# A change to a kernel

A Trainium2 kernel in Tile. Each change is traced through the code before it is run; then its result is given, and at the end why.

## The inputs

The reference program's inputs, by name, type and shape:

~~~text
x: float32 [4, 384, 32, 32]
L0_conv_x_proj_weight: float32 [4, 44, 384]
L0_conv_dt_projs_weight: float32 [4, 384, 12]
L0_conv_dt_projs_bias: float32 [4, 384]
L0_conv_A_logs: float32 [1536, 16]
L0_conv_Ds: float32 [1536]
L0_conv_ln_weight: float32 [384]
L0_conv_ln_bias: float32 [384]
L1_attn_qkv_w: float32 [384, 1152]
L1_attn_qkv_b: float32 [1152]
L1_attn_proj_w: float32 [384, 384]
L1_attn_proj_b: float32 [384]
L1_attn_gate: float32 [384]
L1_ffn_gate_w: float32 [384, 4]
L1_ffn_gate_b: float32 [4]
L1_ffn_w1: float32 [4, 384, 1536]
L1_ffn_b1: float32 [4, 1536]
L1_ffn_w2: float32 [4, 1536, 384]
L1_ffn_b2: float32 [4, 384]
~~~

## The kernel

This version passes the check below. Parts that the changes do not touch are left out, as marked.

~~~python
from contextlib import ExitStack
import numpy as np
import concourse.bass as bass
import concourse.tile as tile
from concourse import mybir
from concourse.bass import ts
from concourse.masks import make_identity
from concourse._compat import with_exitstack
F32 = mybir.dt.float32
AF = mybir.ActivationFunctionType
ALU = mybir.AluOpType
AX = mybir.AxisListType
PSUM = bass.MemoryType.PSUM
P = 128
B, D, HH, WW = 4, 384, 32, 32
L = HH * WW
T = D // P
HB = 512
NH = L // HB
KG, NS, R = 4, 16, 12
XR = R + 2 * NS
GROUPS = 32
GC = D // GROUPS
HEADS, HD, WIN = 6, 64, 64
JB = P // 32
NB = T * JB
SG = 4
NG = NS // SG
LQ = L // 4
KW = P + WIN
NE, HID = 4, 4 * D
CH = 768
NCH, HT = HID // CH, CH // P
NT = L // P
NEG = -1.0e30
def bcast(ap, n):
    return ap.unsqueeze(1).to_broadcast([ap.shape[0], n, ap.shape[1]])
def bcast_last(ap, n):
    return ap.unsqueeze(2).to_broadcast([ap.shape[0], ap.shape[1], n])
def flat(ap):
    return ap.rearrange("p a b -> p (a b)")
def colmajor(ap):
    return ap.rearrange("p (h w) -> p w h", w=WW)
@with_exitstack
def conv_attn_hybrid(
    ctx: ExitStack,
    tc: tile.TileContext,
    x, xw, dtw, dtb, alog, ds_, lnw, lnb,
    qkvw, qkb, vb, pw, pb, ag,
    gw, gb, w1, b1, w2, b2,
    out,
):
    nc = tc.nc
    const = ctx.enter_context(tc.tile_pool(name="const", bufs=1))
    dkeep = ctx.enter_context(tc.tile_pool(name="dkeep", bufs=1, space=bass.MemoryType.DRAM))
    t_dram = dkeep.tile([B, P, T, L], F32, name="t_dram")
    ident = const.tile([P, P], F32, name="ident")
    make_identity(nc, ident)
    mean_w = const.tile([P, P], F32, name="mean_w")
    nc.vector.memset(mean_w, 1.0 / D)
    eps = const.tile([P, 1], F32, name="eps")
    nc.vector.memset(eps, 1e-5)
    def layer_norm(ps_pool, src, c, sq, rs, dst):
        ps = ps_pool.tile([P, HB], F32, tag="ps", name="ps_mean")
        for t in range(T):
            nc.tensor.matmul(ps, mean_w, src[:, t, :], start=t == 0, stop=t == T - 1)
        nc.vector.tensor_tensor(c, src, bcast(ps, T), ALU.subtract)
        nc.gpsimd.tensor_tensor(sq, c, c, ALU.mult)
        ps = ps_pool.tile([P, HB], F32, tag="ps", name="ps_var")
        for t in range(T):
            nc.tensor.matmul(ps, mean_w, sq[:, t, :], start=t == 0, stop=t == T - 1)
        nc.scalar.activation(rs, ps, AF.Sqrt, bias=eps)
        nc.vector.reciprocal(rs, rs)
        nc.vector.tensor_tensor(dst, c, bcast(rs, T), ALU.mult)
    def token_norm(ps_pool, pool, b, dst):
        for h in range(NH):
            c = pool.tile([P, T, HB], F32, tag="ln_c", name="ln_c")
            sq = pool.tile([P, T, HB], F32, tag="ln_sq", name="ln_sq")
            rs = pool.tile([P, HB], F32, tag="ln_rs", name="ln_rs")
            layer_norm(ps_pool, t_sb[:, :, b, ts(h, HB)], c, sq, rs, dst[:, :, ts(h, HB)])
    with ExitStack() as l0:
        c0 = l0.enter_context(tc.tile_pool(name="c0", bufs=1))
        def const_load(src, shape, name):
            dst = c0.tile(shape, F32, name=name)
            nc.sync.dma_start(dst, src)
            return dst
        xw_sb = const_load(xw, [P, T, KG, XR], "xw_sb")
        dtw_sb = const_load(dtw, [R, KG, D], "dtw_sb")
        dtb_sb = const_load(dtb, [P, KG, T], "dtb_sb")
        al_sb = const_load(alog, [P, KG, T, NS], "al_sb")
        ds_sb = const_load(ds_, [P, KG, T], "ds_sb")
        lnw_sb = const_load(lnw, [P, T], "lnw_sb")
        lnb_sb = const_load(lnb, [P, T], "lnb_sb")
        dsum = c0.tile([P, T], F32, name="dsum")
        nc.vector.tensor_reduce(dsum, ds_sb.rearrange("p k t -> p t k"), AX.X, ALU.add)
        sel = c0.tile([P, JB, P], F32, name="sel_j")
        nc.gpsimd.memset(sel, 1.0)
        nc.gpsimd.affine_select(
            sel.rearrange("p j (s d) -> p j s d", s=SG), sel.rearrange("p j (s d) -> p j s d", s=SG),
            pattern=[[-32, JB], [0, SG], [-1, 32]], compare_op=ALU.is_equal, fill=0.0,
            base=0, channel_multiplier=1,
# ... lines 102 to 107 stand in the diff
            row = gm[:, t, :]
            nc.gpsimd.affine_select(
                row, row, pattern=[[-GC, GROUPS], [0, GC]], compare_op=ALU.is_ge,
                fill=0.0, base=P * t, channel_multiplier=1,
            )
            nc.gpsimd.affine_select(
                row, row, pattern=[[GC, GROUPS], [0, GC]], compare_op=ALU.is_ge,
# ... lines 115 to 125 stand in the diff
            ps = ps_s.tile([P, HB], F32, tag="ps", name="ps_al")
            pv = ps[:, : KG * T * NS]
            nc.tensor.matmul(
                pv, sel[:, j, :], al_sb.rearrange("p k t n -> p (k t n)"), start=True, stop=True
            )
            pv = pv.rearrange("p (k t g s) -> p k t g s", k=KG, t=T, g=NG)
            for s in range(SG):
                r = slice(32 * s, 32 * s + 32)
# ... lines 134 to 153 stand in the diff
                    nc.tensor.matmul(
# ... lines 155 to 162 stand in the diff
            ps = ps_s.tile([P, HB], F32, tag="ps", name="ps_gv")
            for m in range(T):
                for t in range(T):
                    nc.tensor.matmul(
# ... lines 167 to 183 stand in the diff
                    if k % 2:
                        rhs = colmajor(u[:, t, :])[:, ts(h, WW // NH), :]
                    else:
                        rhs = u[:, t, ts(h, HB)]
# ... lines 188 to 346 stand in the diff
        nc.scalar.dma_start(t_sb[:, :, b, :], t_dram[b])
    wts = ctx.enter_context(tc.tile_pool(name="wts", bufs=2))
    def expert_weights(e, c):
        w1_sb = wts.tile([P, T, CH], F32, tag="w1", name="w1_sb")
        w2_sb = wts.tile([P, HT, D], F32, tag="w2", name="w2_sb")
        nc.sync.dma_start(w1_sb, w1[e].rearrange("(t p) h -> p t h", p=P)[:, :, ts(c, CH)])
        nc.sync.dma_start(w2_sb, w2[e, ts(c, CH)].rearrange("(j p) d -> p j d", p=P))
        return w1_sb, w2_sb
    with ExitStack() as l1:
        c1 = l1.enter_context(tc.tile_pool(name="c1", bufs=1))
        seq = l1.enter_context(tc.tile_pool(name="seq", bufs=1))
        ln = l1.enter_context(tc.tile_pool(name="ln", bufs=1))
        sm = l1.enter_context(tc.tile_pool(name="sm", bufs=3))
        ps_m = l1.enter_context(tc.tile_pool(name="ps_m", bufs=2, space=PSUM))
        ps_a = l1.enter_context(tc.tile_pool(name="ps_a", bufs=2, space=PSUM))
        ps_t = l1.enter_context(tc.tile_pool(name="ps_t", bufs=1, space=PSUM))
        ps_o = l1.enter_context(tc.tile_pool(name="ps_o", bufs=1, space=PSUM))
        qkvw_sb = c1.tile([P, T, 3 * D], F32, name="qkvw_sb")
        nc.scalar.dma_start(qkvw_sb, qkvw.rearrange("(t p) o -> p t o", p=P))
        pw_sb = c1.tile([P, T, D], F32, name="pw_sb")
        nc.scalar.dma_start(pw_sb, pw.rearrange("(t p) o -> p t o", p=P))
        qkb_sb = c1.tile([P, 2 * T], F32, name="qkb_sb")
        nc.scalar.dma_start(qkb_sb, qkb)
        vb_sb = c1.tile([P, D], F32, name="vb_sb")
        nc.scalar.dma_start(vb_sb, vb.partition_broadcast(P))
        pb_sb = c1.tile([P, T], F32, name="pb_sb")
        nc.scalar.dma_start(pb_sb, pb)
        ag_sb = c1.tile([P, T], F32, name="ag_sb")
        nc.scalar.dma_start(ag_sb, ag)
        mask = c1.tile([P, 2, KW], F32, name="mask")
        nc.gpsimd.memset(mask, 0.0)
        for m in range(2):
            row = mask[:, m, :]
            nc.gpsimd.affine_select(
                row, row, pattern=[[-1, KW]], compare_op=ALU.is_ge, fill=NEG,
                base=WIN, channel_multiplier=1,
            )
            nc.gpsimd.affine_select(
                row, row, pattern=[[1, KW]], compare_op=ALU.is_ge, fill=NEG,
                base=0, channel_multiplier=-1,
            )
        nc.gpsimd.memset(mask[:, 1, :WIN], NEG)
        scale = 1.0 / float(np.sqrt(HD))
        expert = {0: expert_weights(0, 0)}
        for b in range(B):
            xn = seq.tile([P, T, L], F32, tag="xn", name="xn")
            token_norm(ps_m, ln, b, xn)
            q = seq.tile([P, T, L], F32, tag="q", name="q")
            k = seq.tile([P, T, WIN + L], F32, tag="k", name="k")
            nc.gpsimd.memset(k[:, :, :WIN], 0.0)
            for h in range(NH):
                for o in range(2 * T):
                    ps = ps_m.tile([P, HB], F32, tag="ps", name="ps_qk")
                    for t in range(T):
                        nc.tensor.matmul(
                            ps, qkvw_sb[:, t, ts(o, P)], xn[:, t, ts(h, HB)],
                            start=t == 0, stop=t == T - 1,
                        )
                    if o < T:
                        dst = q[:, o, ts(h, HB)]
                    else:
                        dst = k[:, o - T, WIN + h * HB : WIN + (h + 1) * HB]
                    nc.scalar.activation(dst, ps, AF.Identity, bias=qkb_sb[:, o : o + 1])
            v = seq.tile([P, NT + 1, D], F32, tag="v", name="v")
            nc.gpsimd.memset(v[:WIN, 0, :], 0.0)
            for a in range(NT + 1):
                lo, hi = max(0, a * P - WIN), min(L, a * P + P - WIN)
                p0 = lo - (a * P - WIN)
                p1 = p0 + hi - lo
                ps = ps_m.tile([P, HB], F32, tag="ps", name="ps_v")
                for t in range(T):
                    nc.tensor.matmul(
                        ps[p0:p1, :D], xn[:, t, lo:hi], qkvw_sb[:, t, 2 * D :],
                        start=t == 0, stop=t == T - 1,
                    )
                nc.vector.tensor_tensor(v[p0:p1, a, :], ps[p0:p1, :D], vb_sb[p0:p1, :], ALU.add)
            o_sb = seq.tile([P, T, L], F32, tag="o", name="o_sb")
            for qb in range(NT):
                for hp in range(T):
                    ps = ps_a.tile([P, 2, HB], F32, tag="ps", name="ps_s")
                    for j in range(2):
                        r = slice(j * HD, (j + 1) * HD)
                        nc.tensor.matmul(
                            ps[:, j, :KW], q[r, hp, ts(qb, P)], k[r, hp, qb * P : qb * P + KW],
# ... lines 431 to 433 left out
                    nc.vector.tensor_tensor(
                        s, ps[:, :, :KW], bcast(mask[:, 1 if qb == 0 else 0, :], 2), ALU.add
# ... lines 436 to 438 left out
                    nc.vector.tensor_scalar(mx, mx, -scale, None, ALU.mult)
                    sums = sm.tile([P, 2], F32, tag="sums", name="sums")
                    for j in range(2):
                        nc.scalar.activation(
                            s[:, j, :], s[:, j, :], AF.Exp, bias=mx[:, j : j + 1], scale=scale,
                            accum_out=sums[:, j : j + 1],
                        )
                    nc.vector.reciprocal(sums, sums)
                    nc.vector.tensor_tensor(s, s, bcast_last(sums, KW), ALU.mult)
                    pt = ps_t.tile([P, 2, 2, P], F32, tag="pt", name="pt")
                    for j in range(2):
                        nc.tensor.transpose(pt[:, 0, j, :], s[:, j, :P], ident)
                        nc.tensor.transpose(pt[:WIN, 1, j, :], s[:, j, P:], ident)
                    at = sm.tile([P, 2, 2, P], F32, tag="at", name="at")
                    nc.scalar.copy(at[:, 0], pt[:, 0])
                    nc.vector.tensor_copy(at[:WIN, 1], pt[:WIN, 1])
                    po = ps_o.tile([P, P], F32, tag="po", name="po")
                    for j in range(2):
                        r = slice(j * HD, (j + 1) * HD)
                        hc = slice((2 * hp + j) * HD, (2 * hp + j + 1) * HD)
                        nc.tensor.matmul(
                            po[r, :], v[:, qb, hc], at[:, 0, j, :], start=True, stop=False
                        )
                        nc.tensor.matmul(
                            po[r, :], v[:WIN, qb + 1, hc], at[:WIN, 1, j, :], start=False, stop=True
                        )
                    nc.scalar.activation(
                        o_sb[:, hp, ts(qb, P)], po, AF.Copy, scale=ag_sb[:, hp : hp + 1]
                    )
            for h in range(NH):
                for m in range(T):
                    ps = ps_m.tile([P, HB], F32, tag="ps", name="ps_p")
                    for t in range(T):
                        nc.tensor.matmul(
                            ps, pw_sb[:, t, ts(m, P)], o_sb[:, t, ts(h, HB)],
                            start=t == 0, stop=t == T - 1,
                        )
                    th = t_sb[:, m, b, ts(h, HB)]
                    nc.vector.scalar_tensor_tensor(th, ps, pb_sb[:, m : m + 1], th, ALU.add, ALU.add)
    c2 = ctx.enter_context(tc.tile_pool(name="c2", bufs=1))
# ... lines 479 to 484 left out
    b2_sb = c2.tile([NE, D], F32, name="b2_sb")
    nc.scalar.dma_start(b2_sb, b2)
    sel = c2.tile([NE, NE, P], F32, name="sel")
    nc.gpsimd.memset(sel, 1.0)
    nc.gpsimd.affine_select(
        sel, sel, pattern=[[-1, NE], [0, P]], compare_op=ALU.is_equal, fill=0.0,
        base=0, channel_multiplier=1,
    )
    xn = c2.tile([P, T, B, L], F32, name="xn2")
    gates = c2.tile([NE, B, L], F32, name="gates")
    with ExitStack() as rt:
        ln = rt.enter_context(tc.tile_pool(name="ln2", bufs=1))
        rp = rt.enter_context(tc.tile_pool(name="rp", bufs=2))
        ps_m = rt.enter_context(tc.tile_pool(name="ps_r", bufs=2, space=PSUM))
        for b in range(B):
            token_norm(ps_m, ln, b, xn[:, :, b, :])
            ps = ps_m.tile([P, NT, NE], F32, tag="lg", name="ps_lg")
            for a in range(NT):
                for t in range(T):
                    nc.tensor.matmul(
                        ps[:, a, :], xn[:, t, b, ts(a, P)], gw_sb[:, t, :],
# ... lines 506 to 508 left out
            nc.vector.tensor_tensor(p, ps, bcast(gb_sb, NT), ALU.add)
            r = rp.tile([P, NT], F32, tag="r", name="r")
            nc.vector.tensor_reduce(r, p, AX.X, ALU.max)
            nc.vector.tensor_tensor(p, p, bcast_last(r, NE), ALU.subtract)
            nc.scalar.activation(p, p, AF.Exp)
            nc.vector.tensor_reduce(r, p, AX.X, ALU.add)
            nc.vector.reciprocal(r, r)
            nc.vector.tensor_tensor(p, p, bcast_last(r, NE), ALU.mult)
# ... lines 517 to 529 left out
            nc.vector.tensor_reduce(rank, cmp, AX.X, ALU.add)
            nc.vector.tensor_scalar(rank, rank, 2.0, None, ALU.is_lt)
            nc.vector.tensor_tensor(p, p, rank, ALU.mult)
            nc.vector.tensor_reduce(r, p, AX.X, ALU.add)
            nc.vector.tensor_scalar(r, r, 1e-9, None, ALU.add)
            nc.vector.reciprocal(r, r)
            nc.vector.tensor_tensor(p, p, bcast_last(r, NE), ALU.mult)
            for h in range(NH):
                ps = ps_m.tile([NE, HB], F32, tag="gt", name="ps_gt")
                for a in range(HB // P):
                    nc.tensor.transpose(ps[:, ts(a, P)], p[:, h * (HB // P) + a, :], ident)
                nc.vector.tensor_copy(gates[:, b, ts(h, HB)], ps)
    hid = ctx.enter_context(tc.tile_pool(name="hid", bufs=2))
    ps_h = ctx.enter_context(tc.tile_pool(name="ps_h", bufs=3, space=PSUM))
    ps_g = ctx.enter_context(tc.tile_pool(name="ps_g", bufs=1, space=PSUM))
    ps_f = ctx.enter_context(tc.tile_pool(name="ps_f", bufs=1, space=PSUM))
    for i in range(NE * NCH):
        e, c = divmod(i, NCH)
        w1_sb, w2_sb = expert.pop(i)
        if i + 1 < NE * NCH:
            expert[i + 1] = expert_weights(*divmod(i + 1, NCH))
        for s in range(B * NH):
            b, h = divmod(s, NH)
            g_ps = ps_g.tile([P, HB], F32, tag="g", name="g_ps")
            nc.tensor.matmul(
                g_ps, sel[:, e, :], gates[:, b, ts(h, HB)],
# ... lines 556 to 558 left out
            nc.scalar.copy(g, g_ps)
            hs = hid.tile([P, HT, HB], F32, tag="hs", name="hs")
            for j in range(HT):
                ps = ps_h.tile([P, HB], F32, tag="ps", name="ps_hid")
                for t in range(T):
                    nc.tensor.matmul(
                        ps, w1_sb[:, t, ts(j, P)], xn[:, t, b, ts(h, HB)],
# ... lines 566 to 568 left out
                nc.scalar.activation(hs[:, j, :], ps, AF.Gelu, bias=b1_sb[:, e, jj : jj + 1])
                nc.vector.tensor_tensor(hs[:, j, :], hs[:, j, :], g, ALU.mult)
            for m in range(T):
                y = ps_f.tile([P, HB], F32, tag=f"y{m}", name="y_ff")
                if i == 0:
                    nc.tensor.matmul(
                        y, b2_sb[:, ts(m, P)], gates[:, b, ts(h, HB)], start=True, stop=False
                    )
                for j in range(HT):
                    nc.tensor.matmul(
                        y, w2_sb[:, j, ts(m, P)], hs[:, j, :],
                        start=i > 0 and j == 0, stop=j == HT - 1,
                    )
                th = t_sb[:, m, b, ts(h, HB)]
                nc.vector.tensor_tensor(th, th, y, ALU.add)
                if i == NE * NCH - 1:
                    nc.sync.dma_start(
                        out[b, ts(m, P)].rearrange("p h w -> p (h w)")[:, ts(h, HB)], th
# ... lines 587 to 590 left out
def kernel(**inputs):
# ... lines 592 to 595 left out
    feeds = {
        "x": a["x"],
        "xw": a["L0_conv_x_proj_weight"].reshape(KG, XR, T, P).transpose(3, 2, 0, 1),
        "dtw": a["L0_conv_dt_projs_weight"].transpose(2, 0, 1),
        "dtb": _channels(a["L0_conv_dt_projs_bias"]),
        "alog": a["L0_conv_A_logs"].reshape(KG, T, P, NS).transpose(2, 0, 1, 3),
        "ds": _channels(a["L0_conv_Ds"].reshape(KG, D)),
# ... lines 603 to 605 left out
        "qkb": qkv_b[: 2 * D].reshape(2 * T, P).T,
        "vb": qkv_b[2 * D :],
# ... lines 608 to 619 left out
    for name, v in feeds.items():
        v = np.ascontiguousarray(v)
        arrays[f"in_{name}_dram"] = v
        args.append(
            nc.dram_tensor(
# ... lines 625 to 627 left out
    args.append(nc.dram_tensor("out_0_dram", (B, D, HH, WW), F32, kind="ExternalOutput").ap())
# ... lines 629 to 632 left out
~~~

## The check

Each version is built for the chip and then run in the instruction-level simulator with its race detector on. The run must end, and the outputs must be finite and agree with the reference within bounds. A version can fail by a data race, a semaphore race, a deadlock, NaN or inf, wrong values, a read of memory that it has not written, or a refusal by the build. The simulator fills memory that was never written with NaN and refuses most reads of bytes that still belong to an earlier tile. Tile gives a tile its slot at its first write; tiles of one tag take their slots in the order in which the code first writes them, while other ready work may be reordered; a deadlock over slots is found when the kernel is built.

## Change 1, to the kernel above

~~~diff
--- before.py
+++ after.py
@@ -102,6 +102,9 @@
         )
         fold = c0.tile([P, 32], F32, name="fold")
         nc.vector.tensor_reduce(fold, ident.rearrange("p (s d) -> p d s", s=SG), AX.X, ALU.add)
+        dg = c0.tile([P, T, P], F32, name="dg")
+        for t in range(T):
+            nc.vector.tensor_scalar(dg[:, t, :], ident, dsum[:, t : t + 1], None, ALU.mult)
         gm = c0.tile([P, T, D], F32, name="gm")
         nc.gpsimd.memset(gm, 1.0 / GC)
         for t in range(T):
@@ -115,11 +118,10 @@
                 fill=0.0, base=GC - 1 - P * t, channel_multiplier=-1,
             )
         keep = l0.enter_context(tc.tile_pool(name="keep", bufs=1))
-        work = l0.enter_context(tc.tile_pool(name="work", bufs=2))
+        work = l0.enter_context(tc.tile_pool(name="work", bufs=1))
         dram = l0.enter_context(tc.tile_pool(name="dram", bufs=2, space=bass.MemoryType.DRAM))
         ps_y = l0.enter_context(tc.tile_pool(name="ps_y", bufs=1, space=PSUM))
-        ps_s = l0.enter_context(tc.tile_pool(name="ps_s", bufs=1, space=PSUM))
-        ps_u = l0.enter_context(tc.tile_pool(name="ps_u", bufs=1, space=PSUM))
+        ps_s = l0.enter_context(tc.tile_pool(name="ps_s", bufs=3, space=PSUM))
         ps_a = l0.enter_context(tc.tile_pool(name="ps_a0", bufs=2, space=PSUM))
         a4 = c0.tile([P, KG, T, JB, NG], F32, name="a4")
         for j in range(JB):
@@ -134,20 +136,30 @@
                 nc.scalar.activation(a4[r, :, :, j, :], pv[r, :, :, :, s], AF.Exp)
         nc.vector.tensor_scalar(a4, a4, -1.0, None, ALU.mult)
         ORDER = (1, 3, 0, 2)
+        turns = [(b, ORDER[ki]) for b in range(B) for ki in range(KG)]
+        blocks = [(i, t, j) for i in range(len(turns)) for t in range(T) for j in range(JB)]
+        NSLOT = len(blocks) * NG
+        TS, IS = JB * NG, NB * NG
+        AHEAD = 3
+        us, xds, bcs, dtrs, spreads = {}, {}, {}, {}, {}
+        zs, das, ys = {}, {}, {}
+        ydr = [dram.tile([KG, D, L], F32, tag="ydr", name="ydr") for _ in range(B)]
         def group_norm(b):
-            xb = keep.tile([P, T, L], F32, tag="xb", name="xb", bufs=2)
+            u = us[b] = keep.tile([P, T, L], F32, tag="u", name="u", bufs=2)
             for t in range(T):
-                nc.sync.dma_start(xb[:, t, :], x[b, ts(t, P)].rearrange("p h w -> p (h w)"))
+                nc.sync.dma_start(u[:, t, :], x[b, ts(t, P)].rearrange("p h w -> p (h w)"))
+            for _ in range(3):
+                yield
             mv = work.tile([P, T, 2], F32, tag="mv", name="mv")
             for t in range(T):
-                st = work.tile([P, NH, 6], F32, tag="st", bufs=4, name="st")
+                st = work.tile([P, NH, 6], F32, tag="st", bufs=2, name="st")
                 for h in range(NH):
-                    nc.vector.bn_stats(st[:, h, :], xb[:, t, ts(h, HB)])
+                    nc.vector.bn_stats(st[:, h, :], u[:, t, ts(h, HB)])
                 nc.vector.bn_aggr(mv[:, t, :], flat(st))
-            mean = work.tile([P, T], F32, tag="mean", name="mean")
+                yield
+            g = work.tile([P, 4, T], F32, tag="g", name="g")
+            mean, g_mean, dev, g_rstd = (g[:, n, :] for n in range(4))
             nc.vector.tensor_copy(mean, mv[:, :, 0])
-            g_mean = work.tile([P, T], F32, tag="g_mean", name="g_mean")
-            g_rstd = work.tile([P, T], F32, tag="g_rstd", name="g_rstd")
             ps = ps_s.tile([P, HB], F32, tag="ps", name="ps_gm")
             for m in range(T):
                 for t in range(T):
@@ -155,8 +167,8 @@
                         ps[:, m : m + 1], gm[:, t, ts(m, P)], mean[:, t : t + 1],
                         start=t == 0, stop=t == T - 1,
                     )
+            yield
             nc.vector.tensor_copy(g_mean, ps[:, :T])
-            dev = work.tile([P, T], F32, tag="dev", name="dev")
             nc.vector.tensor_tensor(dev, mean, g_mean, ALU.subtract)
             nc.vector.tensor_tensor(dev, dev, dev, ALU.mult)
             nc.vector.tensor_tensor(dev, dev, mv[:, :, 1], ALU.add)
@@ -167,17 +179,18 @@
                         ps[:, m : m + 1], gm[:, t, ts(m, P)], dev[:, t : t + 1],
                         start=t == 0, stop=t == T - 1,
                     )
-            nc.scalar.activation(g_rstd, ps[:, :T], AF.Sqrt, bias=eps)
-            nc.vector.reciprocal(g_rstd, g_rstd)
-            u = keep.tile([P, T, L], F32, tag="u", name="u")
+            yield
+            nc.vector.tensor_scalar(g_rstd, ps[:, :T], 1e-5, -0.5, ALU.add, ALU.pow)
             for t in range(T):
                 nc.vector.tensor_scalar(
-                    u[:, t, :], xb[:, t, :], g_mean[:, t : t + 1], g_rstd[:, t : t + 1],
+                    u[:, t, :], u[:, t, :], g_mean[:, t : t + 1], g_rstd[:, t : t + 1],
                     ALU.subtract, ALU.mult,
                 )
-            return xb, u
-        def x_proj(u, k):
-            xd = work.tile([XR, L], F32, tag="xd", name="xd", bufs=1)
+                yield
+        def x_proj(i):
+            b, k = turns[i]
+            u = us[b]
+            xd = xds[i] = work.tile([XR, L], F32, tag="xd", name="xd")
             for h in range(NH):
                 ps = ps_s.tile([P, HB], F32, tag="ps", name="ps_x")
                 for t in range(T):
@@ -188,159 +201,206 @@
                     nc.tensor.matmul(
                         ps[:XR, :], xw_sb[:, t, k, :], rhs, start=t == 0, stop=t == T - 1
                     )
+                yield
                 nc.scalar.copy(xd[:, ts(h, HB)], ps[:XR, :])
-            xdr = dram.tile([XR, L], F32, tag="xdr", name="xdr")
+            yield
+            xdr = bcs[i, "dram"] = dram.tile([XR, L], F32, tag="xdr", name="xdr")
             nc.sync.dma_start(xdr, xd)
-            return xd, xdr
-        def rows(xdr):
-            got = []
-            for g in range(NG):
-                for r in (R + SG * g, R + NS + SG * g):
-                    bc = work.tile([P, L], F32, tag="bc", name="bc", bufs=10)
-                    nc.sync.dma_start(
-                        bc, xdr[r : r + SG, :].unsqueeze(1).to_broadcast([SG, 32, L])
-                    )
-                    got.append(bc)
-            return got
-        def time_steps(u, k, t, xd):
-            dt = work.tile([P, L], F32, tag="dt", name="dt", bufs=1)
-            dtu = work.tile([P, L], F32, tag="dtu", name="dtu")
-            e = work.tile([P, L], F32, tag="e", name="e", bufs=1)
-            ln = work.tile([P, L], F32, tag="ln", name="ln", bufs=1)
-            w = work.tile([P, L], F32, tag="w", name="w", bufs=1)
+        def rows(i, g, c):
+            r = R + c * NS + SG * g
+            bc = bcs[i, g, c] = work.tile([P, L], F32, tag=f"bc{c}", name="bc", bufs=6)
+            nc.sync.dma_start(
+                bc, bcs[i, "dram"][r : r + SG, :].unsqueeze(1).to_broadcast([SG, 32, L])
+            )
+            return iter(())
+        def time_steps(i, t):
+            b, k = turns[i]
+            u, xd = us[b], xds[i]
+            dt = work.tile([P, L], F32, tag="dt", name="dt")
+            e = work.tile([P, L], F32, tag="e", name="e")
+            ln = work.tile([P, L], F32, tag="ln", name="ln")
+            w = work.tile([P, L], F32, tag="w", name="w")
             for h in range(NH):
                 ps = ps_s.tile([P, HB], F32, tag="ps", name="ps_dt")
                 nc.tensor.matmul(
                     ps, dtw_sb[:, k, ts(t, P)], xd[:R, ts(h, HB)], start=True, stop=True
                 )
+                yield
                 nc.scalar.activation(
                     dt[:, ts(h, HB)], ps, AF.Identity, bias=dtb_sb[:, k, t : t + 1]
                 )
+            yield
             nc.scalar.activation(e, dt, AF.Abs)
+            yield
             nc.scalar.activation(e, e, AF.Exp, scale=-1.0)
+            yield
             nc.scalar.activation(w, e, AF.Identity, bias=1.0)
+            yield
             nc.scalar.activation(ln, w, AF.Ln)
+            yield
             nc.vector.scalar_tensor_tensor(w, w, 1.0, e, ALU.subtract, ALU.subtract)
+            yield
             nc.vector.tensor_tensor(ln, ln, w, ALU.subtract)
+            yield
             nc.vector.scalar_tensor_tensor(dt, dt, 0.0, ln, ALU.max, ALU.add)
+            dtr = dtrs[i, t] = dram.tile([2, P, L], F32, tag="dtr", name="dtr", bufs=3)
+            yield
+            nc.sync.dma_start(dtr[0], dt)
             if k % 2:
                 nc.vector.tensor_tensor(
-                    dtu.rearrange("p (w h) -> p w h", w=WW),
+                    e.rearrange("p (w h) -> p w h", w=WW),
                     dt.rearrange("p (w h) -> p w h", w=WW),
                     colmajor(u[:, t, :]),
                     ALU.mult,
                 )
             else:
-                nc.vector.tensor_tensor(dtu, dt, u[:, t, :], ALU.mult)
-            dtr = dram.tile([2, P, L], F32, tag="dtr", name="dtr", bufs=3)
-            nc.sync.dma_start(dtr[0], dt)
-            nc.sync.dma_start(dtr[1], dtu)
-            return dtu, dtr
-        def spread(dtr, j, tag):
-            dst = work.tile([P, L], F32, tag=tag, name=tag, bufs=3)
-            nc.sync.dma_start(dst, dtr[32 * j : 32 * j + 32, :].unsqueeze(0).to_broadcast([SG, 32, L]))
-            return dst
-        def to_channels(ya):
-            yd = dram.tile([P, T, L], F32, tag="yd", name="yd")
+                nc.vector.tensor_tensor(e, dt, u[:, t, :], ALU.mult)
+            yield
+            nc.sync.dma_start(dtr[1], e)
+        def spread(n):
+            i, t, j = blocks[n]
+            for c in range(2):
+                dst = spreads[n, c] = work.tile([P, L], F32, tag=f"dts{c}", name="dts", bufs=3)
+                nc.sync.dma_start(
+                    dst,
+                    dtrs[i, t][c, 32 * j : 32 * j + 32, :].unsqueeze(0).to_broadcast([SG, 32, L]),
+                )
+            return iter(())
+        def finish(b):
+            u = us[b]
+            y_sb = keep.tile([P, T, L], F32, tag="y_sb", name="y_sb")
+            for t in range(T):
+                yk = work.tile([P, KG, L], F32, tag="fin", name="yk")
+                nc.sync.dma_start(yk, ydr[b][:, ts(t, P), :].rearrange("k p l -> p k l"))
+                yield
+                yield
+                for h in range(NH):
+                    ps = ps_s.tile([P, HB], F32, tag="ps", name="ps_ys")
+                    nc.tensor.matmul(ps, dg[:, t, :], u[:, t, ts(h, HB)], start=True, stop=False)
+                    for k in range(KG):
+                        if k % 2:
+                            rhs = yk[:, k, :].rearrange("p (w h) -> p h w", h=HH)
+                            rhs = rhs[:, ts(h, HH // NH), :]
+                        else:
+                            rhs = yk[:, k, ts(h, HB)]
+                        nc.tensor.matmul(ps, ident, rhs, start=False, stop=k == KG - 1)
+                    yield
+                    nc.scalar.copy(y_sb[:, t, ts(h, HB)], ps)
+            yield
+            for h in range(NH):
+                f = work.tile([P, KG * L], F32, tag="fin", name="f")
+                sq = f[:, : T * HB].rearrange("p (t l) -> p t l", t=T)
+                xr = f[:, T * HB : 2 * T * HB].rearrange("p (t l) -> p t l", t=T)
+                rs = f[:, 2 * T * HB : 2 * T * HB + HB]
+                nc.sync.dma_start(
+                    xr, x[b].rearrange("(t p) h w -> p t (h w)", p=P)[:, :, ts(h, HB)]
+                )
+                yh = y_sb[:, :, ts(h, HB)]
+                ps = ps_s.tile([P, HB], F32, tag="ps", name="ps_mean")
+                for t in range(T):
+                    nc.tensor.matmul(ps, mean_w, yh[:, t, :], start=t == 0, stop=t == T - 1)
+                yield
+                nc.vector.tensor_tensor(yh, yh, bcast(ps, T), ALU.subtract)
+                yield
+                nc.scalar.activation(sq, yh, AF.Square)
+                yield
+                ps = ps_s.tile([P, HB], F32, tag="ps", name="ps_var")
+                for t in range(T):
+                    nc.tensor.matmul(ps, mean_w, sq[:, t, :], start=t == 0, stop=t == T - 1)
+                yield
+                nc.vector.tensor_scalar(rs, ps, 1e-5, -0.5, ALU.add, ALU.pow)
+                nc.vector.tensor_tensor(yh, yh, bcast(rs, T), ALU.mult)
+                yield
+                for t in range(T):
+                    nc.scalar.activation(
+                        sq[:, t, :], yh[:, t, :], AF.Gelu,
+                        bias=lnb_sb[:, t : t + 1], scale=lnw_sb[:, t : t + 1],
+                    )
+                yield
+                nc.vector.tensor_tensor(xr, xr, sq, ALU.add)
+                yield
+                nc.sync.dma_start(t_dram[b][:, :, ts(h, HB)], xr)
+        def times_b(s):
+            n, g = divmod(s, NG)
+            z = zs[s] = work.tile([P, L], F32, tag="z", name="z", bufs=7)
+            nc.gpsimd.tensor_tensor(z, spreads[n, 1], bcs[blocks[n][0], g, 0], ALU.mult)
+        def decay(s):
+            n, g = divmod(s, NG)
+            i, t, j = blocks[n]
+            da = das[s] = ps_a.tile([P, L], F32, tag="dA", name="dA")
+            nc.scalar.activation(
+                da, spreads[n, 0], AF.Exp, scale=a4[:, turns[i][1], t, j, g : g + 1]
+            )
+        def scan(s):
+            n, g = divmod(s, NG)
+            i = blocks[n][0]
+            z, da, cc = zs[s], das.pop(s), bcs[i, g, 1]
+            on_pool = g == 1 or (g == 3 and n % 2)
+            h = z if on_pool else da
+            if turns[i][1] >= 2:
+                nc.vector.tensor_tensor_scan(
+                    h[:, ::-1], da[:, ::-1], z[:, ::-1], 0.0, ALU.mult, ALU.add
+                )
+            else:
+                nc.vector.tensor_tensor_scan(h, da, z, 0.0, ALU.mult, ALU.add)
+            if on_pool:
+                nc.gpsimd.tensor_tensor(z, z, cc, ALU.mult)
+            else:
+                nc.vector.tensor_tensor(z, h, cc, ALU.mult)
+        def fold_y(s):
+            n, g = divmod(s, NG)
+            if g == 0:
+                ys[n] = ps_y.tile([P, LQ], F32, tag="y", name="y")
+            z = zs.pop(s)
+            for q in range(4):
+                nc.tensor.matmul(
+                    ys[n][32 * q : 32 * q + 32, :], fold, z[:, ts(q, LQ)],
+                    start=g == 0, stop=g == NG - 1,
+                )
+        def store_y(n):
+            i, t, j = blocks[n]
+            b, k = turns[i]
+            ysb = work.tile([P, LQ], F32, tag="ysb", name="ysb", bufs=2)
+            nc.scalar.copy(ysb, ys.pop(n))
+            yield
+            c = t * P + 32 * j
             for q in range(4):
                 nc.sync.dma_start(
-                    yd.rearrange("(j d) t l -> d t j l", j=JB)[:, :, :, ts(q, LQ)],
-                    ya[32 * q : 32 * q + 32].rearrange("d (t j) l -> d t j l", t=T),
-                )
-            yf = keep.tile([P, T, L], F32, tag="ya", name="yf", bufs=3)
-            nc.sync.dma_start(yf, yd)
-            return yf
-        def scan(k, t, j, g, bb, cc, dts, dtus, du, first):
-            dA = ps_a.tile([P, L], F32, tag="dA", name="dA")
-            nc.scalar.activation(dA, dts, AF.Exp, scale=a4[:, k, t, j, g : g + 1])
-            z = work.tile([P, L], F32, tag="z", name="z", bufs=5)
-            if g % 2 == 0:
-                nc.vector.tensor_tensor(z, du, bb, ALU.mult)
-            else:
-                nc.gpsimd.tensor_tensor(z, dtus, bb, ALU.mult)
-            za, da = z, dA
-            if k >= 2:
-                za, da = z[:, ::-1], dA[:, ::-1]
-            nc.vector.tensor_tensor_scan(za, da, za, 0.0, ALU.mult, ALU.add)
-            nc.gpsimd.tensor_tensor(z, z, cc, ALU.mult)
-            return z
-        def block(k, t, j, bcs, dtu, dtr, ya, add):
-            dts = spread(dtr[0], j, "dts")
-            dtus = spread(dtr[1], j, "dtus")
-            du = ps_u.tile([P, L], F32, tag="du", name="du")
-            for h in range(NH):
-                nc.tensor.matmul(
-                    du[:, ts(h, HB)], sel[:, j, :], dtu[:, ts(h, HB)], start=True, stop=True
-                )
-            y = ps_y.tile([P, LQ], F32, tag="y", name="y")
-            for g in range(NG):
-                z = scan(k, t, j, g, bcs[2 * g], bcs[2 * g + 1], dts, dtus, du, g == 0)
-                for q in range(4):
-                    nc.tensor.matmul(
-                        y[32 * q : 32 * q + 32, :], fold, z[:, ts(q, LQ)],
-                        start=g == 0, stop=g == NG - 1,
-                    )
-            if add:
-                nc.vector.tensor_tensor(ya[:, t * JB + j, :], y, ya[:, t * JB + j, :], ALU.add)
-            else:
-                nc.scalar.copy(ya[:, t * JB + j, :], y)
-        turns = [(b, ki) for b in range(B) for ki in range(KG)]
-        us = {0: group_norm(0)}
-        projected, ready = {}, {}
-        def project(i):
-            b, ki = turns[i]
-            xd, xdr = x_proj(us[b][1], ORDER[ki])
-            projected[i] = xd, rows(xdr)
-        def steps(i, t):
-            b, ki = turns[i]
-            ready[i, t] = time_steps(us[b][1], ORDER[ki], t, projected[i][0])
-        project(0)
-        steps(0, 0)
-        for i, (b, ki) in enumerate(turns):
-            k = ORDER[ki]
-            xb, u = us[b]
-            if ki % 2 == 0:
-                ya = keep.tile([P, NB, LQ], F32, tag="ya", name="ya", bufs=3)
+                    ydr[b][k, c : c + 32, ts(q, LQ)], ysb[32 * q : 32 * q + 32, :]
+                )
+        todo = {}
+        def at(s, f, *a):
+            todo.setdefault(s, []).append((f, a))
+        for b in range(B):
+            s0 = b * KG * IS
+            at(s0 - 60 if b == 0 else s0 - IS - TS, group_norm, b)
+            at(s0 + KG * IS + 4, finish, b)
+        for i in range(len(turns)):
+            s0 = i * IS
+            at(s0 - 42, x_proj, i)
+            for g, c, d in ((0, 0, 22), (0, 1, 21), (1, 0, 20), (1, 1, 19), (2, 0, 5), (3, 0, 4),
+                            (2, 1, 2), (3, 1, 1)):
+                at(s0 - d, rows, i, g, c)
             for t in range(T):
-                dtu, dtr = ready.pop((i, t))
-                for j in range(JB):
-                    block(k, t, j, projected[i][1], dtu, dtr, ya, ki % 2)
-                    if j == 1:
-                        if t + 1 < T:
-                            steps(i, t + 1)
-                        elif i + 1 < len(turns):
-                            if turns[i + 1][0] != b:
-                                us[b + 1] = group_norm(b + 1)
-                            project(i + 1)
-                            steps(i + 1, 0)
-            if ki == 1:
-                ycol = to_channels(ya)
-            if ki == KG - 1:
-                y_sb = to_channels(ya)
-                for t in range(T):
-                    nc.vector.scalar_tensor_tensor(
-                        y_sb[:, t, :], u[:, t, :], dsum[:, t : t + 1], y_sb[:, t, :],
-                        ALU.mult, ALU.add,
-                    )
-                    nc.vector.tensor_tensor(
-                        y_sb[:, t, :].rearrange("p (h w) -> p h w", w=WW),
-                        y_sb[:, t, :].rearrange("p (h w) -> p h w", w=WW),
-                        ycol[:, t, :].rearrange("p (w h) -> p h w", h=HH),
-                        ALU.add,
-                    )
-                for h in range(NH):
-                    sq = work.tile([P, T, HB], F32, tag="e", name="sq", bufs=1)
-                    rs = work.tile([P, HB], F32, tag="ln", name="rs", bufs=1)
-                    yh = y_sb[:, :, ts(h, HB)]
-                    layer_norm(ps_s, yh, yh, sq, rs, yh)
-                    for t in range(T):
-                        nc.scalar.activation(
-                            sq[:, t, :], yh[:, t, :], AF.Gelu,
-                            bias=lnb_sb[:, t : t + 1], scale=lnw_sb[:, t : t + 1],
-                        )
-                    xh = xb[:, :, ts(h, HB)]
-                    nc.vector.tensor_tensor(xh, xh, sq, ALU.add)
-                    nc.sync.dma_start(t_dram[b][:, :, ts(h, HB)], xh)
+                at(s0 + t * TS - 24, time_steps, i, t)
+        for n in range(len(blocks)):
+            at((n - 2) * NG, spread, n)
+            at((n + 1) * NG + 1, store_y, n)
+        with tc.manual_schedule():
+            active = []
+            s = min(todo)
+            while todo or active or s < NSLOT + 2:
+                if 0 <= s + AHEAD < NSLOT:
+                    times_b(s + AHEAD)
+                if 0 <= s + 1 < NSLOT:
+                    decay(s + 1)
+                if 0 <= s < NSLOT:
+                    scan(s)
+                if 0 <= s - 1 < NSLOT:
+                    fold_y(s - 1)
+                active += [f(*a) for f, a in todo.pop(s, [])]
+                active = [g for g in active if next(g, g) is not g]
+                s += 1
     resid = ctx.enter_context(tc.tile_pool(name="resid", bufs=1))
     t_sb = resid.tile([P, T, B, L], F32, name="t_sb")
     for b in range(B):
~~~

### Trace

1. Hunks in order.
- `dg` [P,T,P] is added in `c0`, from `ident` and `dsum`.
- Pools: `work` drops to bufs=1, `ps_s` rises to 3, `ps_u` goes, `ps_y` stays at 1, `ps_a` stays at 2.
- `group_norm` normalises `u` in place (tag `u`, bufs=2) and uses `ALU.pow`.
- `x_proj` becomes a generator writing tag `xd`, now without its own bufs.
- `rows` has tags `bc0`/`bc1` (6 each). `time_steps` yields between operations and uses `e` for dt·u. `spread` has tags `dts0`/`dts1` (3 each).
- `finish` sums four directions from `ydr` (DRAM, bufs=2) and uses tag `fin`.
- `times_b`, `decay`, `scan`, `fold_y` and `store_y` form a software pipeline over `z` (7), `dA` (2), `y` (1) and `ysb` (2).
- A `todo` table and a loop run it all under `tc.manual_schedule()`.

2. Constants. `turns` has 16 entries and `blocks` has 192, so NSLOT=768, TS=16, IS=48. In a step s the loop writes `times_b(s+3)`, `decay(s+1)`, `scan(s)`, `fold_y(s-1)`, then starts the `todo` entries, then advances each active generator once.

3. PSUM banks. `y` takes 1, `ps` takes 3, and `dA` [P,1024] F32 takes 2 × 2 = 4. The total is 8 of 8.

4. SBUF. `keep`: u 24K, y_sb 12K. `work`: bc 48K, dts 24K, z 28K, dt/e/ln/w 16K, xd 4K, fin 16K, ysb 2K, small rest. Constants come to about 20K. That is near 195K of the roughly 208K the Trainium skill gives in "SBUF — State Buffer", so space fits.

5. Operand legality. The GpSimd operations touch `z`, `spreads` and `bcs`, all SBUF. `scan` reads `da` in PSUM and `z` in SBUF, one PSUM tensor input. When `h = da`, the following multiply reads one PSUM and one SBUF tensor. Output is fp32 everywhere. Nothing illegal is visible.

6. Does `z` run out? Tile s+3 is written at step s while s+2, s+1, s and s-1 live: 5 of 7. `dA`: `decay(s+1)` coexists with tile s, and tile s-1 was last read in `scan(s-1)`. Two slots suffice.

7. Do `bc` rows recycle in time? For c=0, turn i+1's g=2 row is written at s0+43. It needs the g=0 row, last used for slot s0+44 by `times_b` at step s0+41. Its g=3 row at s0+44 needs g=1, last used at s0+42. For c=1, g=2 at s0+46 needs slot s0+44, scanned at s0+44; g=3 at s0+47 needs s0+45. All closed. `spread(n)` at 4n-8 needs block n-3, whose last `decay` is at 4n-10. Closed.

8. Is `ydr` complete before `finish(b)`? The last `store_y` starts at 192(b+1)+1 and issues its DMAs one step later; `finish` starts at +4. The stores cover every k, c and q, and the tracked dependency orders them. `u` of image b-1 is last read about s0(b)+11, and `group_norm(b+1)` writes at s0(b)+128. In `f`, sq is columns 0:1536, xr 1536:3072, rs 3072:3584, all inside 4096 and each written before being read.

9. Single-slot `y`. `fold_y(4n)` runs at step 4n+1 and writes `ys[n]` with start. `store_y(n-1)` is placed at `n*NG+1`, that is also 4n+1, but is started after `fold_y` in that step. So PE's first write of y(n) waits for a ScalarE copy written later in the code. The engines have separate streams, so this alone is no cycle if the order is kept per engine: the copy needs only earlier folds. It matters what stands before that copy on ScalarE.

10. Single-slot `xd`. `xd = xds[i] = work.tile([XR, L], F32, tag="xd", name="xd")` has one slot. Turn i starts at s0. `at(s0 - 42, x_proj, i)` puts `x_proj(i+1)` at s0+6. Its trips are:
- s0+6: h=0 matmuls into a `ps`.
- s0+7: `nc.scalar.copy(xd[:, ts(h, HB)], ps[:XR, :])`, the first write of xd(i+1), then h=1 matmuls into a second `ps`.
- s0+8: second copy.

`at(s0 + t * TS - 24, time_steps, i, t)` puts `time_steps(i,2)` at s0+8. It reads `xd[:R, ts(h, HB)]` of xd(i) at s0+8 (h=0) and s0+9 (h=1).

11. So is xd(i) still live when xd(i+1) claims the only slot? With i=0, s0=0: the ScalarE copy of step 7 needs xd(0) released, and xd(0) is released only after PE's matmuls of steps 8 and 9. ScalarE's queue is strict FIFO (Trainium skill, "PSUM — Partial Sum Buffer"), so everything later on ScalarE stands behind that copy if code order is kept.

12. Can PE reach its step 9 matmul? At step 9 `fold_y(8)` comes first. 8 is a multiple of 4, so it starts y(2) and needs the slot of y(1). That slot is freed by `store_y(1)`, placed at (1+1)·4+1 = 9, a ScalarE copy behind the stuck copy of step 7. The chain closes: copy(7) waits for the step 9 matmul, which stands behind `fold_y(8)`, which waits for copy(9), which stands behind copy(7).

13. A second ring through `ps`. The tiles at steps 6, 7 and 8 are x h=0, x h=1 and dt h=0, filling all three slots. The first two are read by the stuck copies; the third is read by the ScalarE Identity activation of step 9, also behind them. The dt h=1 tile at step 9 has no slot, so the matmul that would free xd(0) cannot be issued even without step 12.

14. Is this a corner or every turn? The same offsets hold for all i up to 14, and the first meeting is at step 7. Turn 0 itself has no predecessor for `xd`, so `x_proj(0)` at -42 passes. A scheduler allowed to lift the step 9 activation and `store_y` copy above the step 7 copy could untie it, but the block is opened with `manual_schedule()`, which names code order. What exactly it permits is not printed.

15. Weighing. Arithmetic, coverage, bank count and space close. The single `xd` slot, claimed one step before its previous tile's last readers, gives two rings under code order, certain from the first turn. The build is expected to find the slot deadlock before any value is computed.

Verdict before the run: it deadlocks (chance of passing: 17 in 100).

### Result

The version deadlocked.

~~~text
DeadlockException: Deadlock detected!
Tile xd_371 (needed by I-386, InstTensorCopy from kernel.py::205) is waiting for a slot of tag 'xd' (without tag= or offset=, a tile's tag is its name) of pool 'work' (bufs=1); all of that tag's slots are held by xd_202.
Tile y_418 (needed by I-419, InstMatmult from kernel.py::356) is waiting for a slot of tag 'y' (without tag= or offset=, a tile's tag is its name) of pool 'ps_y' (bufs=1); all of that tag's slots are held by y_350.
If the tiles on a line above must be live at the same time, raise bufs= for their tag or give some of them another tag.
  line 689, in kernel: with tile.TileContext(nc) as tc:
~~~

## Trying a fix

Steps 10 to 12 hold: xd_371 and xd_202 are xd(1) and xd(0), y_418 and y_350 are y(2) and y(1). A repair must place the first copy into xd(i+1) after s0+9. Starting x_proj at s0 - 38 does so without another slot.

~~~diff
--- before.py
+++ after.py
@@ -378,5 +378,5 @@
         for i in range(len(turns)):
             s0 = i * IS
-            at(s0 - 42, x_proj, i)
+            at(s0 - 38, x_proj, i)
             for g, c, d in ((0, 0, 22), (0, 1, 21), (1, 0, 20), (1, 1, 19), (2, 0, 5), (3, 0, 4),
                             (2, 1, 2), (3, 1, 1)):
~~~

The first xd(i+1) copy moves from s0+7 to s0+11, two steps after the last matmul that reads xd(i). xdr is written at s0-35, before time_steps at s0-24 and rows at s0-22. Space is unchanged, and x_proj, time_steps and finish together keep at most three ps tiles live. The y wait remains but resolves once ScalarE moves. Values and races stay untested, because the build stopped first. Chance of passing: 84 in 100.

The patched version was refused by the build.

~~~text
DOES NOT COMPILE: (TensorScalarPtr: I-198)Source Kernel "kernel:"File "kernel.py",line 183 [INTERNAL_ERROR] [NCC_IXCG864] ISA check failed
 6# 0x0000556C83C4F59B in bin/walrus_driver
[cut]
~~~

### A second try, on top of the first

The first fault is gone: no slot deadlock is reported now, and another fault that it hid shows. The message, cut at its end, names TensorScalarPtr I-198 at line 183, NCC_IXCG864, ISA check failed. Counting from the hunk start at 179, line 183 is the `g_rstd` `tensor_scalar` with `ALU.add, ALU.pow`, which the change put in place of Sqrt and reciprocal. The message does not name the operand. `ALU.pow` is the likely cause: the instruction's output and PSUM input are plain fp32, and `ALU.pow` appears in none of the printed lines before the change. `finish` makes the same call on `rs`. A repair has to give 1/sqrt(ps + 1e-5) by legal instructions at both places. The previous pair with `eps` does so and leaves the in-place normalisation and pipeline alone.

~~~diff
--- before.py
+++ after.py
@@ -181,5 +181,6 @@
                     )
             yield
-            nc.vector.tensor_scalar(g_rstd, ps[:, :T], 1e-5, -0.5, ALU.add, ALU.pow)
+            nc.scalar.activation(g_rstd, ps[:, :T], AF.Sqrt, bias=eps)
+            nc.vector.reciprocal(g_rstd, g_rstd)
             for t in range(T):
                 nc.vector.tensor_scalar(
@@ -309,5 +310,6 @@
                     nc.tensor.matmul(ps, mean_w, sq[:, t, :], start=t == 0, stop=t == T - 1)
                 yield
-                nc.vector.tensor_scalar(rs, ps, 1e-5, -0.5, ALU.add, ALU.pow)
+                nc.scalar.activation(rs, ps, AF.Sqrt, bias=eps)
+                nc.vector.reciprocal(rs, rs)
                 nc.vector.tensor_tensor(yh, yh, bcast(rs, T), ALU.mult)
                 yield
~~~

Both replacements are instructions the passing kernel used for the same values, and each Sqrt reads a ps written one trip earlier, so ScalarE waits on no matmul behind a fold_y of its own step. Tiles and slots do not change. The remaining risk is another refused instruction, or a wrong value or race in the pipeline, since no version of the change has yet been simulated. Chance of passing: 83 in 100.

The patched version passed the check.

The patched version passed the check and was not run on a chip. Both faults are cured for the check, and the pipeline stays. It gives up four steps of the projection's head start and the one-instruction form at two places. The pass bears out the refused call at line 183, not `ALU.pow` alone as its cause, and the `rs` hunk was not tested alone. Try 1's "A repair must place the first copy" is too strong: a second `xd` slot also lets that copy go ahead.

## Why change 1 failed

When all slots of a tag are held, the tag's next tile is written only after the last reader of the tile whose slot it takes, so that reader may not depend, through an engine's order, on anything behind the write. This comes from the code and the deadlock message. Before the change `xd` also had one slot, but the code wrote `steps(i, 2)` ahead of `project(i + 1)`, so every reader came before the new write.

The second rule comes from the build: a call that Tile accepts may still be refused by the ISA check at code generation. The two `tensor_scalar` calls with `ALU.add, ALU.pow` replaced a Sqrt activation and a `reciprocal`. The refusal named the first of them, and the build passed once both were put back.

On a chip. The build stops while the instructions are being ordered, so no program exists and nothing reaches a chip.

The trace in hindsight. Steps 10 to 12 decided it, and they hold. Step 8 is false: "last read about s0(b)+11". In `finish` the `u` matmuls fall at offsets 6, 7, 10, 11, 14 and 15, so the last is s0(b)+15, still before 128. Step 5's "Nothing illegal is visible" fails too, because the refused call stands in the diff, and the step never tested the new `ALU.pow` calls. The deadlock hid them, and the build refused the first once the order was mended. Step 14 left open what `manual_schedule()` may move; the result settles that the ring was not untied. The `ps` ring of step 13 is in the code but unreported, and the patched version removes it as well.

To carry over. When a change staggers work over steps with hand-written offsets, compare, for each tag, the step of the first write of the tile that takes over a slot with the step of the last read of the tile that held it, and look at what stands between them on each engine. Check every newly used ALU operation separately, since an ordering fault can hide its refusal.
